# A change to a kernel

A Trainium2 kernel in raw Bass. Each change is traced through the code before it is run; then its result is given, and at the end why.

## The inputs

From the reference program:

~~~python
kernel_name = 'mk_xattn_ffn_d1_seqx_r8_c6ff44'
~~~

The reference program's inputs, by name, type and shape:

~~~text
x: float32 [64, 64, 128]
ctx_1024: float32 [64, 64, 128]
mask_1x1xSxS2_bk1: bool [1, 1, 64, 64]
mask_BxS2_bf0: bool [64, 64]
L0_xattn_Wq: float32 [128, 128]
L0_xattn_bq: float32 [128]
L0_xattn_Wk: float32 [128, 128]
L0_xattn_bk: float32 [128]
L0_xattn_Wv: float32 [128, 128]
L0_xattn_bv: float32 [128]
L0_ffn_w1: float32 [512, 128]
L0_ffn_b1: float32 [512]
L0_ffn_w2: float32 [128, 512]
L0_ffn_b2: float32 [128]
~~~

## The kernel

This version passes the check below. Parts that the changes do not touch are left out, as marked.

~~~python
from contextlib import ExitStack
import concourse.bass as bass
from concourse import mybir
ALU = mybir.AluOpType
ACT = mybir.ActivationFunctionType
F32 = mybir.dt.float32
F16 = mybir.dt.float16
F8 = mybir.dt.float8e4
U8 = mybir.dt.uint8
AX_X = mybir.AxisListType.X
B, S, D, H, HD = 64, 64, 128, 16, 8
FF = 4 * D
HALF = 4
GB = 2 * HALF
# ... lines 15 to 38 stand in the diff
        def sb(name, shape, dt):
            return stack.enter_context(nc.sbuf_tensor(name, shape, dt))
        def psum(name, shape, dt):
# ... lines 42 to 50 stand in the diff
        wq_sb, wk_sb, wv_sb = (sb(n, [128, D], F32) for n in ("wq_sb", "wk_sb", "wv_sb"))
        bq_sb, bk_sb = (sb(n, [128, 1], F32) for n in ("bq_sb", "bk_sb"))
        bv_sb = sb("bv_sb", [128, D], F32)
# ... lines 54 to 56 left out
        w2_q = sb("w2_q", [128, 4, D], F8)
        b2_sb = sb("b2_sb", [1, D], F32)
# ... lines 59 to 68 stand in the diff
        var_eps = [sb(f"var_eps{n}", [128, HALF], F32) for n in range(2)]
        minus_half = sb("minus_half", [128, HALF], F32)
        rstd = [sb(f"rstd{n}", [128, HALF], F32) for n in range(2)]
        normed = [sb(f"normed{n}", [128, HALF, D], F32) for n in range(2)]
# ... lines 73 to 84 stand in the diff
        p32 = sb("p32", [128, 2, 512], F32)
        p_hi = sb("p_hi", [128, 4, 512], F16)
        p_lo = sb("p_lo", [128, 4, 512], F16)
# ... lines 88 to 92 left out
        ffn16 = sb("ffn16", [128, HALF, D], F16)
        ps_s1 = psum("ps_s1", [128, 2, 512], F32)
        ps_s2 = psum("ps_s2", [128, 2, 512], F32)
        ps_pv = psum("ps_pv", [128, 2, 512], F32)
        ps_a = psum("ps_a", [128, 512], F32)
        ps_c = psum("ps_c", [128, 512], F32)
        weights_in, consts_in = sem("weights_in"), sem("consts_in")
        q_zeroed, k_zeroed, v_zeroed = sem("q_zeroed"), sem("k_zeroed"), sem("v_zeroed")
        masks_in, km_ready, km_stored, w2_ready, mask_rows_set = (
            sem("masks_in"), sem("km_ready"), sem("km_stored"), sem("w2_ready"), sem("mask_rows_set"))
        x_in, x_rest_in, ctx_loaded, half_set = sem("x_in"), sem("x_rest_in"), sem("ctx_loaded"), sem("half_set")
        bn_done = [sem("bn_done0"), sem("bn_done1")]
        var_done = [sem("var_done0"), sem("var_done1")]
        mv_done = [sem("mv_done0"), sem("mv_done1")]
        rstd_done = [sem("rstd_done0"), sem("rstd_done1")]
        normed_done = [sem("normed_done0"), sem("normed_done1")]
        ctx_t_ps, ctx_t_ready = sem("ctx_t_ps"), sem("ctx_t_ready")
        normed_t_ps = [sem("normed_t_ps0"), sem("normed_t_ps1")]
        normed_t_ready = [sem("normed_t_ready0"), sem("normed_t_ready1")]
# ... lines 112 to 117 stand in the diff
        s1_ps, max_done, neg_hi_done, neg_lo_done = sem("s1_ps"), sem("max_done"), sem("neg_hi_done"), sem("neg_lo_done")
        max_t_ps, max_rows_ready = sem("max_t_ps"), sem("max_rows_ready")
        s2_ps, exp_done, p_hi_done, p_lo_done = sem("s2_ps"), sem("exp_done"), sem("p_hi_done"), sem("p_lo_done")
        pv_ps, sum_done, inv_done, attn_q_done = sem("pv_ps"), sem("sum_done"), sem("inv_done"), sem("attn_q_done")
        attn_in, x1_done = sem("attn_in"), sem("x1_done")
        f1_ps, h_done, f2_ps, ffn16_done, y_done, y_out = (
            sem("f1_ps"), sem("h_done"), sem("f2_ps"), sem("ffn16_done"), sem("y_done"), sem("y_out"))
        passed_sp, passed_act, passed_pool, passed_dve = (
            sem("passed_sp"), sem("passed_act"), sem("passed_pool"), sem("passed_dve"))
        def later(i):
            return not isinstance(i, int) or i >= 0
# ... lines 129 to 134 stand in the diff
        @block.sync
        def _(sp):
            def load(dst, src, signal):
                sp.dma_start(dst, src).then_inc(signal, 16)
# ... lines 139 to 141 left out
            def load_ctx(g):
                if later(g - 1):
                    sp.wait_ge(ctx_t_ps, g)
                for half in range(2):
                    load(part(ctx_sb, half).unsqueeze(1), token_tiles(ctx_in, g, half), ctx_loaded)
            def store_parts(g, scratch, hi, lo, hi_ready, lo_ready, order, stored):
# ... lines 148 to 185 stand in the diff
                    sp.wait_ge(max_rows_in, 16 * g)
# ... lines 187 to 193 stand in the diff
                    sp.wait_ge(x1_done, g)
                for head_half in range(2):
                    for half in range(2):
                        load(part(attn, half)[:, :, head_half],
                             part(attn_q, head_half)[:, half].rearrange("p j h d -> p j (h d)"), attn_in)
# ... lines 199 to 205 stand in the diff
                             (w1_sb, w1), (b1_sb, b1), (b2_sb, b2), (id16_sb, ident16)):
                load(dst[:], src, weights_in)
            load(w2_sb[:], w2, weights_in)
# ... lines 209 to 293 stand in the diff
                act.wait_ge(ctx_t_ps, g + 1)
                nc.scalar.copy(ctx_t[:], ps_a[:]).then_inc(ctx_t_ready, 1)
            def high_part(g, high, ready, bias, product, stored):
                act.wait_ge(product, g + 1)
                if later(g - 1):
                    act.wait_ge(stored, 48 * g)
                nc.scalar.activation(high[:], ps_a[:], ACT.Identity, bias=bias[:, 0:1]).then_inc(ready, 1)
            def normed_out(g, n, ps):
                act.wait_ge(normed_t_ps[n], g + 1)
                nc.scalar.copy(normed_t[n][:], ps[:]).then_inc(normed_t_ready[n], 1)
            def max_rows_out(g):
                act.wait_ge(max_t_ps, g + 1)
# ... lines 306 to 323 stand in the diff
                if later(g - 1) or n >= 4:
                    act.wait_ge(pv_ps, 8 * g + n - 3)
                nc.scalar.activation(p_hi[:, n % 4], ps_s2[:, n % 2], ACT.Exp, scale=HD ** -0.5).then_inc(p_hi_done, 1)
                if later(g - 1) or n >= 2:
# ... lines 328 to 370 stand in the diff
                dve.wait_ge(bn_done[n], HALF * (g + 1))
                dve.sem_inc(passed_dve, 1)
                for j in range(HALF):
                    nc.vector.bn_aggr(mean_var[n][:, j], stats[n][:, j]).then_inc(mv_done[n], 1)
                dve.wait_ge(mv_done[n], HALF * (g + 1))
# ... lines 376 to 383 stand in the diff
                                            ALU.mult).then_inc(normed_done[n], 1)
            def low_part(g, low, ready, bias, high, hi_ready, stored):
                dve.wait_ge(hi_ready, g + 1)
                if later(g - 1):
# ... lines 388 to 396 stand in the diff
                nc.vector.tensor_reduce(row_max[:, n // 2, 8 * (n % 2):8 * (n % 2) + 8],
                                        ps_s1[:, n % 2].rearrange("p (h k) -> p h k", h=8), AX_X,
                                        ALU.max).then_inc(max_done, 1)
            def negate_maxima(i):
# ... lines 401 to 403 left out
                nc.vector.tensor_scalar(neg_max[:, :, 0], row_max[:], -1.0 / MAX_SCALE, None, ALU.mult).then_inc(neg_hi_done, 1)
                dve.wait_ge(neg_hi_done, i + 1)
                nc.vector.scalar_tensor_tensor(out=neg_max[:, :, 1], in0=row_max[:], scalar=-1.0 / MAX_SCALE,
                                               in1=neg_max[:, :, 0], op0=ALU.mult, op1=ALU.subtract).then_inc(neg_lo_done, 1)
            def low_p(i, n):
                dve.wait_ge(exp_done, 8 * i + n + 1)
                if later(i - 1) or n >= 4:
                    dve.wait_ge(pv_ps, 8 * i + n - 3)
                nc.vector.tensor_tensor(p_lo[:, n % 4], p32[:, n % 2], p_hi[:, n % 4], ALU.subtract).then_inc(p_lo_done, 1)
            def attention_out(i, pair):
# ... lines 414 to 431 left out
            def residual(i):
                dve.wait_ge(attn_in, 64 * (i + 1))
                xs = x_all[:, bass.ds(i * HALF, HALF), :]
                nc.vector.tensor_tensor(xs, xs, attn[:].rearrange("p j m c -> p j (m c)"), ALU.add).then_inc(x1_done, 1)
                dve.wait_ge(x1_done, i + 1)
# ... lines 437 to 501 stand in the diff
                return t[:].rearrange("p (j n s) -> p n j s", j=HALF, n=2)
# ... lines 503 to 509 stand in the diff
            def keys(g):
# ... lines 511 to 518 stand in the diff
                last.then_inc(v_ps, 1)
            def transpose_normed(g, n, ps):
                pe.wait_ge(normed_done[n], HALF * (g + 1))
                for j in range(HALF):
# ... lines 523 to 553 stand in the diff
                    pe.wait_ge(max_rows_in, 16 * (i + 1))
                if later(i - 1) or n >= 2:
# ... lines 556 to 565 stand in the diff
                if n % 4 == 0 and (later(i - 1) or n >= 4):
                    pe.wait_ge(attn_q_done, 4 * i + n // 2)
                pe.wait_ge(p_hi_done, 8 * i + n + 1)
                pe.wait_ge(p_lo_done, 8 * i + n + 1)
# ... lines 570 to 578 stand in the diff
                if c == 0:
                    pe.wait_ge(normed_t_ready[1], i + 1)
                else:
                    pe.wait_ge(h_done, 4 * i + c)
                nc.tensor.matmul(ps_c[:], w1_sb[:, c * 128:(c + 1) * 128], normed_t[1][:], start=True,
                                 stop=True).then_inc(f1_ps, 1)
            def ffn_down(i):
                pe.wait_ge(h_done, 4 * (i + 1))
                nc.tensor.matmul(ps_c[:], ones16[:], b2_q[:].rearrange("p j d -> p (j d)"), start=True, stop=False,
                                 skip_group_check=True)
                for j in range(HALF):
                    for c in range(4):
                        last = nc.tensor.matmul(ps_c[:, j * D:(j + 1) * D], h_q[:, c, j * 128:(j + 1) * 128], w2_q[:, c],
# ... lines 592 to 646 stand in the diff
    from concourse.bass_utils import run_bass_kernel_spmd
    def by_feature_of_head(w):
# ... lines 649 to 661 stand in the diff
# ... lines 662 to 680 left out
~~~

## The check

Each version is built for the chip and then run in the instruction-level simulator with its race detector on. The run must end, and the outputs must be finite and agree with the reference within bounds. A version can fail by a data race, a semaphore race, a deadlock, NaN or inf, wrong values, a read of memory that it has not written, or a refusal by the build. The simulator fills memory that was never written with NaN and refuses most reads of bytes that still belong to an earlier tile.

## Change 1, to the kernel above

~~~diff
--- before.py
+++ after.py
@@ -15,24 +15,26 @@
 GT = GB * S
 NG = B // GB
 TERMS = 3
-KR = TERMS * HD
-ROW_MAX, ROW_KM, ROW_KM_DIAG, ROW_MASK = 48, 52, 54, 64
+TR = TERMS * HD
+KR = TR + 2
+ROW_CONST, ROW_MAX, ROW_MASK = 24, 2 * KR, 64
 MASKED = 4096.0
 MAX_SCALE = 1024.0
 EPS = 1e-5
-STACK_IN = 16 * 6
+STACK_IN = 16 * 4
 VC = HD + 1
 def constant_rows():
     import numpy as np
-    out = np.zeros((2, 128 - ROW_MAX, HALF, 2, S), np.float16)
+    out = np.zeros((2, 128 - ROW_CONST, HALF, 2, S), np.float16)
     for half in range(2):
-        out[1, half * 2:half * 2 + 2, :, half] = MAX_SCALE
-        out[0, ROW_KM - ROW_MAX + half, :, half] = MASKED
-        out[1, ROW_KM - ROW_MAX + half, :, half] = 2 * MASKED
+        row = ROW_MAX - ROW_CONST + 2 * half
+        out[1, row:row + 2, :, half] = MAX_SCALE
+        out[0, (half + 1) * KR - 1 - ROW_CONST, :, half] = MASKED
+        out[1, (half + 1) * KR - 1 - ROW_CONST, :, half] = 2 * MASKED
         for p in range(S):
-            out[0, ROW_MASK - ROW_MAX + p, :, half, p] = MASKED
-            out[1, ROW_MASK - ROW_MAX + p, :, half, p] = 2 * MASKED
-    return out.reshape(2, 128 - ROW_MAX, 2 * HALF * S)
+            out[0, ROW_MASK - ROW_CONST + p, :, half, p] = MASKED
+            out[1, ROW_MASK - ROW_CONST + p, :, half, p] = 2 * MASKED
+    return out.reshape(2, 128 - ROW_CONST, 2 * HALF * S)
 def xattn_ffn(nc, x, ctx_in, mask_q, mask_t, key_mask, wq, bq, wk, bk, wv, bv, w1, b1, w2, b2,
               ident, ident16, diag_rows, out):
     with ExitStack() as stack:
@@ -42,9 +44,9 @@
             return stack.enter_context(nc.psum_tensor(name, shape, dt))
         def sem(name):
             return stack.enter_context(nc.semaphore(name))
-        q_scratch = nc.dram_tensor("q_scratch", [NG, 2, TERMS * HD, H, HALF * S], F16, kind="Internal").ap()
-        k_scratch = nc.dram_tensor("k_scratch", [NG, 2, TERMS * HD, H, HALF * S], F16, kind="Internal").ap()
-        km_scratch = nc.dram_tensor("km_scratch", [2, B, S], F16, kind="Internal").ap()
+        q_scratch = nc.dram_tensor("q_scratch", [NG, 2, KR, H, HALF * S], F16, kind="Internal").ap()
+        k_scratch = nc.dram_tensor("k_scratch", [NG, 2, KR, H, HALF * S], F16, kind="Internal").ap()
+        km_scratch = nc.dram_tensor("km_scratch", [2 * NG, HALF * S], F16, kind="Internal").ap()
         max_scratch = nc.dram_tensor("max_scratch", [2, 2, H, HALF * S], F16, kind="Internal").ap()
         id_sb = sb("id_sb", [128, 128], F32)
         id16_sb = sb("id16_sb", [128, 128], F16)
@@ -59,10 +61,9 @@
         b2_q = sb("b2_q", [1, 4, D], F16)
         ones16 = sb("ones16", [1, 128], F16)
         mask_sb = sb("mask_sb", [128, 2, S], U8)
-        km_u8 = sb("km_u8", [B, 2, S], U8)
-        km16 = sb("km16", [B, 2, S], F16)
+        km_u8 = sb("km_u8", [B, S], U8)
+        km16 = sb("km16", [B, S], F16)
         x_all = sb("x_all", [128, NG * HALF, D], F32)
-        y_sb = sb("y_sb", [128, HALF, D], F32)
         ctx_sb = sb("ctx_sb", [128, HALF, D], F32)
         stats = [sb(f"stats{n}", [128, HALF, 6], F32) for n in range(2)]
         mean_var = [sb(f"mean_var{n}", [128, HALF, 2], F32) for n in range(2)]
@@ -73,12 +74,12 @@
         ctx_t = sb("ctx_t", [128, GT], F32)
         normed_t = [sb(f"normed_t{n}", [128, GT], F32) for n in range(2)]
         q_hi, q_lo, k_hi, k_lo = (sb(n, [128, GT], F16) for n in ("q_hi", "q_lo", "k_hi", "k_lo"))
-        v32 = sb("v32", [128, NG * HALF, D], F32)
-        v_diag = sb("v_diag", [128, 2, HALF, 2, H, VC], F16)
-        q_flat = sb("q_flat", [128, H, HALF * S], F16)
-        k_flat = sb("k_flat", [128, H, HALF * S], F16)
-        q_diag = sb("q_diag", [128, H, HALF, 2, S], F16)
-        k_diag = sb("k_diag", [128, H, HALF, 2, S], F16)
+        v32 = [sb(f"v32_{p}", [128, HALF, D], F32) for p in range(2)]
+        v_diag = [sb(f"v_diag{p}", [128, 2, HALF, 2, H, VC], F16) for p in range(2)]
+        q_flat = [sb(f"q_flat{p}", [128, H, HALF * S], F16) for p in range(2)]
+        k_flat = [sb(f"k_flat{p}", [128, H, HALF * S], F16) for p in range(2)]
+        q_diag = [sb(f"q_diag{p}", [128, H, HALF, 2, S], F16) for p in range(2)]
+        k_diag = [sb(f"k_diag{p}", [128, H, HALF, 2, S], F16) for p in range(2)]
         row_max = sb("row_max", [128, HALF, H], F32)
         neg_max = sb("neg_max", [128, HALF, 2, H], F16)
         max_rows = sb("max_rows", [2 * H, 2, HALF, S], F16)
@@ -112,6 +113,7 @@
         k_ps, k_hi_ready, k_lo_ready = sem("k_ps"), sem("k_hi_ready"), sem("k_lo_ready")
         q_ps, q_hi_ready, q_lo_ready = sem("q_ps"), sem("q_hi_ready"), sem("q_lo_ready")
         v_ps, v32_ready, v_hi_ready, v_ready = sem("v_ps"), sem("v32_ready"), sem("v_hi_ready"), sem("v_ready")
+        km_rows_stored = sem("km_rows_stored")
         k_stored, q_stored = sem("k_stored"), sem("q_stored")
         s1_in, s2_in, max_rows_in, max_rows_stored = (
             sem("s1_in"), sem("s2_in"), sem("max_rows_in"), sem("max_rows_stored"))
@@ -129,6 +131,10 @@
         def token_tiles(ap, g, half):
             rows = ap.rearrange("(n j) s d -> s n j d", j=HALF)
             return rows[:, bass.ds(2 * g + half, 1)]
+        def stages(i):
+            if not isinstance(i, int):
+                return (True,) * 5
+            return tuple(0 <= g < NG for g in (i + 2, i + 1, i, i - 1, i - 2))
         def part(t, half):
             return t[half * S:(half + 1) * S]
         block = stack.enter_context(nc.Block())
@@ -148,38 +154,31 @@
                 sp.wait_ge(hi_ready, g + 1)
                 sp.wait_ge(lo_ready, g + 1)
                 for t, which in enumerate(order):
-                    load(scratch[bass.ds(g, 1), :, t * HD:(t + 1) * HD].rearrange("g n d h t -> (g d h) n t"),
+                    load(scratch[bass.ds(g, 1), :, 1 + t * HD:1 + (t + 1) * HD].rearrange("g n d h t -> (g d h) n t"),
                          (hi, lo)[which][:].rearrange("p (n t) -> p n t", n=2), stored)
-            def km_flat(g):
-                return km_scratch[0].rearrange("(n j) s -> n (j s)", j=HALF)[bass.ds(2 * g, 2)].unsqueeze(1).broadcast_to(
-                    [2, H, HALF * S])
-            def km_diag(g):
-                return km_scratch[1].rearrange("(g j) s -> g (j s)", j=GB)[bass.ds(g, 1)].unsqueeze(1).broadcast_to(
-                    [1, H, GT])
             def load_stacks(g, flat, diag, flat_scratch, diag_scratch, signal):
                 for half in range(2):
-                    rows = slice(half * KR, (half + 1) * KR)
-                    load(flat[rows], flat_scratch[bass.ds(g, 1), half].rearrange("g p h t -> (g p) h t"), signal)
-                    load(diag[rows, :, :, half],
-                         diag_scratch[bass.ds(g, 1), half].rearrange("g p h (j s) -> (g p) h j s", j=HALF), signal)
-                load(flat[ROW_KM:ROW_KM + 2], km_flat(g), signal)
-                load(diag[ROW_KM_DIAG:ROW_KM_DIAG + 1].rearrange("p h j n s -> p h (j n s)"), km_diag(g), signal)
-            def load_s1(g):
-                if later(g - 1):
-                    sp.wait_ge(s1_ps, 8 * g)
+                    row = half * KR
+                    load(flat[row + 1:row + KR],
+                         flat_scratch[bass.ds(g, 1), half, 1:KR].rearrange("g p h t -> (g p) h t"), signal)
+                    load(diag[row:row + KR - 1, :, :, half],
+                         diag_scratch[bass.ds(g, 1), half, 0:KR - 1].rearrange("g p h (j s) -> (g p) h j s", j=HALF), signal)
+            def load_s1(g, p):
+                if later(g - 2):
+                    sp.wait_ge(s1_ps, 8 * (g - 1))
                 sp.sem_inc(passed_sp, 1)
                 sp.wait_ge(q_stored, 48 * (g + 1))
                 sp.wait_ge(k_stored, 48 * (g + 1))
-                load_stacks(g, k_flat, q_diag, k_scratch, q_scratch, s1_in)
-            def load_s2(g):
-                if later(g - 1):
-                    sp.wait_ge(s2_ps, 8 * g)
-                load_stacks(g, q_flat, k_diag, q_scratch, k_scratch, s2_in)
+                load_stacks(g, k_flat[p], q_diag[p], k_scratch, q_scratch, s1_in)
+            def load_s2(g, p):
+                if later(g - 2):
+                    sp.wait_ge(s2_ps, 8 * (g - 1))
+                load_stacks(g, q_flat[p], k_diag[p], q_scratch, k_scratch, s2_in)
             def store_k(g):
                 store_parts(g, k_scratch, k_hi, k_lo, k_hi_ready, k_lo_ready, (0, 1, 0), k_stored)
             def store_q(g):
                 store_parts(g, q_scratch, q_hi, q_lo, q_hi_ready, q_lo_ready, (0, 0, 1), q_stored)
-            def load_max_rows(g):
+            def load_max_rows(g, p):
                 sp.wait_ge(max_rows_ready, g + 1)
                 sp.sem_inc(passed_sp, 1)
                 if later(g - 1):
@@ -187,7 +186,7 @@
                 load(max_scratch.rearrange("n p h t -> (p h) n t"), max_rows[:].rearrange("p n j s -> p n (j s)"),
                      max_rows_stored)
                 sp.wait_ge(max_rows_stored, 16 * (g + 1))
-                load(q_flat[ROW_MAX:ROW_MAX + 4], max_scratch.rearrange("n p h t -> (n p) h t"), max_rows_in)
+                load(q_flat[p][ROW_MAX:ROW_MAX + 4], max_scratch.rearrange("n p h t -> (n p) h t"), max_rows_in)
             def regroup_attention(g):
                 sp.wait_ge(attn_q_done, 4 * (g + 1))
                 if later(g - 1):
@@ -199,7 +198,8 @@
             def store_y(g):
                 sp.wait_ge(y_done, g + 1)
                 for half in range(2):
-                    load(token_tiles(out, g, half), part(y_sb, half).unsqueeze(1), y_out)
+                    load(token_tiles(out, g, half),
+                         x_all[half * S:(half + 1) * S, bass.ds(g * HALF, HALF), :].unsqueeze(1), y_out)
             load_x(0, x_in)
             load_ctx(0)
             for dst, src in ((id_sb, ident), (wk_sb, wk), (bk_sb, bk), (wq_sb, wq), (bq_sb, bq), (wv_sb, wv),
@@ -209,85 +209,91 @@
             load(bv_sb[:], bv.broadcast_to([128, D]), weights_in)
             for g in range(1, NG):
                 load_x(g, x_rest_in)
-            sp.wait_ge(q_zeroed, 1)
-            sp.wait_ge(k_zeroed, 1)
-            for n, diag in enumerate((q_diag, k_diag)):
-                load(diag[ROW_MAX:128].rearrange("p h j n s -> p h (j n s)"),
-                     diag_rows[n].unsqueeze(1).broadcast_to([128 - ROW_MAX, H, GT]), consts_in)
             sp.wait_ge(km_ready, 1)
-            load(km_scratch.rearrange("o b s -> b o s"), km16[:], km_stored)
+            load(km_scratch.rearrange("n (j s) -> (n j) s", j=HALF), km16[:], km_stored)
+            sp.wait_ge(q_zeroed, 2)
+            sp.wait_ge(k_zeroed, 2)
+            for p in range(2):
+                for n, diag in enumerate((q_diag[p], k_diag[p])):
+                    load(diag[ROW_CONST:128].rearrange("p h j n s -> p h (j n s)"),
+                         diag_rows[n].unsqueeze(1).broadcast_to([128 - ROW_CONST, H, GT]), consts_in)
             sp.wait_ge(km_stored, 16)
-            sp.wait_ge(consts_in, 32)
-            sp.wait_ge(mask_rows_set, 4)
-            def step(i, has_a, has_m, has_b, has_c):
+            for scratch in (q_scratch, k_scratch):
+                for row in (0, KR - 1):
+                    load(scratch[:, :, row].rearrange("g n h t -> (g n) h t"),
+                         km_scratch.unsqueeze(1).broadcast_to([2 * NG, H, HALF * S]), km_rows_stored)
+            sp.wait_ge(km_rows_stored, 64)
+            sp.wait_ge(consts_in, 64)
+            sp.wait_ge(mask_rows_set, 8)
+            def step(i, p):
+                has_a, has_m, has_b, has_c1, has_c2 = stages(i)
+                if has_m:
+                    load_s2(i + 1, 1 - p)
                 if has_a and not (isinstance(i, int) and i == -2):
                     load_ctx(i + 2)
-                if has_m:
-                    load_s2(i + 1)
-                    load_max_rows(i + 1)
-                if has_b:
-                    regroup_attention(i)
                 if has_a:
                     store_k(i + 2)
                     store_q(i + 2)
-                    load_s1(i + 2)
-                if has_c:
-                    store_y(i - 1)
-            step(-2, True, False, False, False)
-            step(-1, True, True, False, False)
-            step(0, True, True, True, False)
-            step(1, True, True, True, True)
-            with sp.Fori(2, NG - 2) as i:
-                step(i, True, True, True, True)
-            step(NG - 2, False, True, True, True)
-            step(NG - 1, False, False, True, True)
-            step(NG, False, False, False, True)
+                    load_s1(i + 2, p)
+                if has_m:
+                    load_max_rows(i + 1, 1 - p)
+                if has_b:
+                    regroup_attention(i)
+                if has_c2:
+                    store_y(i - 2)
+            for i in range(-2, 2):
+                step(i, i % 2)
+            with sp.Fori(2, NG - 3, 2) as i:
+                step(i, 0)
+                step(i + 1, 1)
+            for i in range(NG - 2, NG + 2):
+                step(i, i % 2)
             sp.wait_ge(y_out, 32 * NG)
         @block.gpsimd
         def _(pool):
             nc.gpsimd.dma_start(mask_sb[ROW_MASK:128, 0], mask_q).then_inc(masks_in, 16)
             nc.gpsimd.dma_start(mask_sb[ROW_MASK:128, 1], mask_t).then_inc(masks_in, 16)
             nc.gpsimd.dma_start(km_u8[:], key_mask).then_inc(masks_in, 16)
-            nc.gpsimd.memset(k_diag[:].rearrange("p h j n s -> p (h j n s)"), 0.0).then_inc(k_zeroed, 1)
-            nc.gpsimd.memset(v_diag[:].rearrange("p t j n h c -> p (t j n h c)"), 0.0).then_inc(v_zeroed, 1)
-            def split_v(g):
+            for p in range(2):
+                nc.gpsimd.memset(k_diag[p][0:32].rearrange("p h j n s -> p (h j n s)").bitcast(F32), 0.0).then_inc(k_zeroed, 1)
+                pool.wait_ge(k_zeroed, p + 1)
+                nc.gpsimd.memset(v_diag[p][:].rearrange("p t j n h c -> p (t j n h c)"), 0.0).then_inc(v_zeroed, 1)
+                pool.wait_ge(v_zeroed, p + 1)
+            def split_v(g, p):
                 pool.wait_ge(v32_ready, g + 1)
-                if later(g - 1):
-                    pool.wait_ge(pv_ps, 8 * g)
-                src = v32[:, bass.ds(HALF * g, HALF)].rearrange("p j (h d) -> p j h d", h=H)
+                if later(g - 2):
+                    pool.wait_ge(pv_ps, 8 * (g - 1))
+                src = v32[p][:].rearrange("p j (h d) -> p j h d", h=H)
                 for half in range(2):
                     pool.sem_inc(passed_pool, 1)
-                    nc.gpsimd.tensor_copy(part(v_diag, half)[:, 0, :, half, :, 0:HD], part(src, half)).then_inc(v_hi_ready, 1)
+                    nc.gpsimd.tensor_copy(part(v_diag[p], half)[:, 0, :, half, :, 0:HD], part(src, half)).then_inc(v_hi_ready, 1)
                     pool.wait_ge(v_hi_ready, 2 * g + half + 1)
                 for half in range(2):
                     pool.sem_inc(passed_pool, 1)
-                    nc.gpsimd.tensor_tensor(part(v_diag, half)[:, 1, :, half, :, 0:HD], part(src, half),
-                                            part(v_diag, half)[:, 0, :, half, :, 0:HD], ALU.subtract).then_inc(v_ready, 1)
+                    nc.gpsimd.tensor_tensor(part(v_diag[p], half)[:, 1, :, half, :, 0:HD], part(src, half),
+                                            part(v_diag[p], half)[:, 0, :, half, :, 0:HD], ALU.subtract).then_inc(v_ready, 1)
                     pool.wait_ge(v_ready, 2 * g + half + 1)
             def inverse_deviation(g, n):
                 pool.wait_ge(var_done[n], g + 1)
-                if later(g - 1):
-                    pool.wait_ge(normed_done[n], HALF * g)
                 nc.gpsimd.tensor_tensor(rstd[n][:], var_eps[n][:], minus_half[:], ALU.pow).then_inc(rstd_done[n], 1)
                 pool.wait_ge(rstd_done[n], g + 1)
             nc.gpsimd.memset(minus_half[:], -0.5).then_inc(half_set, 1)
             pool.wait_ge(half_set, 1)
-            def step(i, has_a, has_m, has_b, has_c):
-                if has_c:
-                    inverse_deviation(i - 1, 1)
+            def step(i, p):
+                has_a, has_m, has_b, has_c1, has_c2 = stages(i)
                 if has_a:
                     inverse_deviation(i + 2, 0)
                 if has_m:
-                    split_v(i + 1)
-            step(-2, True, False, False, False)
-            step(-1, True, True, False, False)
-            step(0, True, True, True, False)
-            step(1, True, True, True, True)
-            with pool.Fori(2, NG - 2) as i:
-                step(i, True, True, True, True)
-            step(NG - 2, False, True, True, True)
-            step(NG - 1, False, False, True, True)
-            step(NG, False, False, False, True)
+                    split_v(i + 1, 1 - p)
+                if has_c1:
+                    inverse_deviation(i - 1, 1)
+            for i in range(-2, 2):
+                step(i, i % 2)
+            with pool.Fori(2, NG - 3, 2) as i:
+                step(i, 0)
+                step(i + 1, 1)
+            for i in range(NG - 2, NG + 2):
+                step(i, i % 2)
         @block.scalar
         def _(act):
             def context_out(g):
@@ -306,18 +312,14 @@
                 if later(g - 1):
                     act.wait_ge(max_rows_stored, 16 * g)
                 nc.scalar.copy(max_rows[:].rearrange("p n j s -> p j n s"),
-                               ps_c[0:2 * H].bitcast(F16)[:, 0:GT].rearrange("p (j n s) -> p j n s", j=HALF, n=2)
+                               ps_s1[0:2 * H, 0].bitcast(F16)[:, 0:GT].rearrange("p (j n s) -> p j n s", j=HALF, n=2)
                                ).then_inc(max_rows_ready, 1)
             def hidden(g, c):
                 act.wait_ge(f1_ps, 4 * g + c + 1)
-                if c == 0 and later(g - 1):
-                    act.wait_ge(f2_ps, g)
                 act.sem_inc(passed_act, 1)
                 nc.scalar.activation(h_q[:, c], ps_c[:], ACT.Relu, bias=b1_sb[:, c:c + 1], saturate=False).then_inc(h_done, 1)
             def ffn_out(g):
                 act.wait_ge(f2_ps, g + 1)
-                if later(g - 1):
-                    act.wait_ge(y_done, g)
                 nc.scalar.copy(ffn16[:].rearrange("p j d -> p (j d)"), ps_c[:]).then_inc(ffn16_done, 1)
             def exponentials(g, n):
                 act.wait_ge(s2_ps, 8 * g + n + 1)
@@ -328,43 +330,40 @@
                     act.wait_ge(p_lo_done, 8 * g + n - 1)
                 nc.scalar.activation(p32[:, n % 2], ps_s2[:, n % 2], ACT.Exp, scale=HD ** -0.5).then_inc(exp_done, 1)
             act.wait_ge(weights_in, 16 * 12)
-            def step(i, has_a, has_m, has_b, has_c):
-                if has_b:
-                    for n in range(8):
+            def step(i, p):
+                has_a, has_m, has_b, has_c1, has_c2 = stages(i)
+                for n in range(8):
+                    if has_b:
                         exponentials(i, n)
-                if has_a:
-                    context_out(i + 2)
+                    if has_a and n == 0:
+                        context_out(i + 2)
+                    if has_a and n == 1:
+                        high_part(i + 2, k_hi, k_hi_ready, bk_sb, k_ps, k_stored)
+                    if has_c2 and n == 2:
+                        normed_out(i - 2, 1, ps_c)
+                    if has_a and n == 3:
+                        normed_out(i + 2, 0, ps_a)
+                    if has_c2 and n == 4:
+                        hidden(i - 2, 0)
+                    if has_a and n == 4:
+                        high_part(i + 2, q_hi, q_hi_ready, bq_sb, q_ps, q_stored)
+                    if has_c2 and n >= 6:
+                        hidden(i - 2, n - 5)
                 if has_m:
                     max_rows_out(i + 1)
-                if has_a:
-                    high_part(i + 2, k_hi, k_hi_ready, bk_sb, k_ps, k_stored)
-                if has_c:
-                    normed_out(i - 1, 1, ps_c)
-                    hidden(i - 1, 0)
-                if has_a:
-                    normed_out(i + 2, 0, ps_a)
-                if has_c:
-                    hidden(i - 1, 1)
-                if has_a:
-                    high_part(i + 2, q_hi, q_hi_ready, bq_sb, q_ps, q_stored)
-                if has_c:
-                    hidden(i - 1, 2)
-                    hidden(i - 1, 3)
-                    ffn_out(i - 1)
-            step(-2, True, False, False, False)
-            step(-1, True, True, False, False)
-            step(0, True, True, True, False)
-            step(1, True, True, True, True)
-            with act.Fori(2, NG - 2) as i:
-                step(i, True, True, True, True)
-            step(NG - 2, False, True, True, True)
-            step(NG - 1, False, False, True, True)
-            step(NG, False, False, False, True)
+                if has_c2:
+                    hidden(i - 2, 3)
+                    ffn_out(i - 2)
+            for i in range(-2, 2):
+                step(i, i % 2)
+            with act.Fori(2, NG - 3, 2) as i:
+                step(i, 0)
+                step(i + 1, 1)
+            for i in range(NG - 2, NG + 2):
+                step(i, i % 2)
         @block.vector
         def _(dve):
             def norm_stats(g, n):
-                if later(g - 1):
-                    dve.wait_ge(rstd_done[n], g)
                 dve.sem_inc(passed_dve, 1)
                 for j in range(HALF):
                     nc.vector.bn_stats(stats[n][:, j], x_all[:, bass.ds(g * HALF + j, 1), :].rearrange("p a d -> p (a d)")).then_inc(bn_done[n], 1)
@@ -376,8 +375,6 @@
                 nc.vector.tensor_scalar(var_eps[n][:], mean_var[n][:, :, 1], EPS, None, ALU.add).then_inc(var_done[n], 1)
             def norm_apply(g, n):
                 dve.wait_ge(rstd_done[n], g + 1)
-                if later(g - 1):
-                    dve.wait_ge(normed_t_ps[n], g)
                 for j in range(HALF):
                     nc.vector.tensor_scalar(normed[n][:, j], x_all[:, bass.ds(g * HALF + j, 1), :].rearrange("p a d -> p (a d)"),
                                             mean_var[n][:, j, 0:1], rstd[n][:, j:j + 1], ALU.subtract,
@@ -388,9 +385,9 @@
                     dve.wait_ge(stored, 48 * g)
                 nc.vector.scalar_tensor_tensor(out=low[:], in0=ps_a[:], scalar=bias[:, 0:1], in1=high[:],
                                                op0=ALU.add, op1=ALU.subtract).then_inc(ready, 1)
-            def biased_v(g):
+            def biased_v(g, p):
                 dve.wait_ge(v_ps, g + 1)
-                nc.vector.tensor_tensor(v32[:, bass.ds(HALF * g, HALF)], ps_a[:].rearrange("p (j d) -> p j d", j=HALF),
+                nc.vector.tensor_tensor(v32[p][:], ps_a[:].rearrange("p (j d) -> p j d", j=HALF),
                                         bv_sb[:].unsqueeze(1).broadcast_to([128, HALF, D]), ALU.add).then_inc(v32_ready, 1)
             def maxima(i, n):
                 dve.wait_ge(s1_ps, 8 * i + n + 1)
@@ -437,65 +434,68 @@
                 norm_stats(i, 1)
             def add_ffn(i):
                 dve.wait_ge(ffn16_done, i + 1)
-                if later(i - 1):
-                    dve.wait_ge(y_out, 32 * i)
-                nc.vector.tensor_tensor(y_sb[:], x_all[:, bass.ds(i * HALF, HALF), :], ffn16[:], ALU.add).then_inc(y_done, 1)
-            nc.vector.memset(q_diag[:].rearrange("p h j n s -> p (h j n s)"), 0.0).then_inc(q_zeroed, 1)
-            nc.vector.memset(k_flat[32:64].rearrange("p h t -> p (h t)"), MASKED).then_inc(mask_rows_set, 1)
-            nc.vector.memset(q_flat[32:64].rearrange("p h t -> p (h t)"), 2 * MASKED).then_inc(mask_rows_set, 1)
+                xs = x_all[:, bass.ds(i * HALF, HALF), :]
+                nc.vector.tensor_tensor(xs, xs, ffn16[:], ALU.add).then_inc(y_done, 1)
+            for p in range(2):
+                nc.vector.memset(q_diag[p][0:32].rearrange("p h j n s -> p (h j n s)").bitcast(F32), 0.0).then_inc(q_zeroed, 1)
+                nc.vector.memset(k_flat[p][0:64].rearrange("p h t -> p (h t)"), MASKED).then_inc(mask_rows_set, 1)
+                nc.vector.memset(q_flat[p][0:64].rearrange("p h t -> p (h t)"), 2 * MASKED).then_inc(mask_rows_set, 1)
             nc.vector.memset(ones16[:], 1.0).then_inc(w2_ready, 1)
             dve.wait_ge(masks_in, 48)
             nc.vector.tensor_scalar(km16[:], km_u8[:], -MASKED, None, ALU.mult).then_inc(km_ready, 1)
-            for n, flat in enumerate((k_flat, q_flat)):
-                nc.vector.tensor_scalar(flat[ROW_MASK:128].rearrange("p h (j s) -> p (h j) s", s=S),
-                                        mask_sb[ROW_MASK:128, n].unsqueeze(1).broadcast_to([S, H * HALF, S]),
-                                        -MASKED, None, ALU.mult).then_inc(mask_rows_set, 1)
+            for p in range(2):
+                for n, flat in enumerate((k_flat[p], q_flat[p])):
+                    nc.vector.tensor_scalar(flat[ROW_MASK:128].rearrange("p h (j s) -> p (h j) s", s=S),
+                                            mask_sb[ROW_MASK:128, n].unsqueeze(1).broadcast_to([S, H * HALF, S]),
+                                            -MASKED, None, ALU.mult).then_inc(mask_rows_set, 1)
             dve.wait_ge(weights_in, 16 * 12)
             dve.wait_ge(x_in, 32)
             nc.vector.tensor_scalar(w2_q[:], w2_sb[:], 1.0, None, ALU.mult, saturate=False).then_inc(w2_ready, 1)
             nc.vector.tensor_copy(b2_q[:], b2_sb[:].unsqueeze(1).broadcast_to([1, 4, D])).then_inc(w2_ready, 1)
-            dve.wait_ge(v_zeroed, 1)
-            for half in range(2):
-                nc.vector.memset(part(v_diag, half)[:, 0, :, half, :, HD], 1.0).then_inc(w2_ready, 1)
-            def step(i, has_a, has_m, has_b, has_c):
+            dve.wait_ge(v_zeroed, 2)
+            for p in range(2):
+                for half in range(2):
+                    nc.vector.memset(part(v_diag[p], half)[:, 0, :, half, :, HD], 1.0).then_inc(w2_ready, 1)
+            def step(i, p):
+                has_a, has_m, has_b, has_c1, has_c2 = stages(i)
                 for n in range(8):
+                    if has_b and n == 7:
+                        attention_out(i, 0)
                     if has_m:
                         maxima(i + 1, n)
                     if has_b and n >= 1:
                         low_p(i, n - 1)
-                    if has_c and n == 0:
-                        residual(i - 1)
+                    if has_a and n == 0:
+                        norm_stats(i + 2, 0)
                     if has_a and n == 1:
-                        norm_stats(i + 2, 0)
-                    if has_c and n == 3:
-                        norm_apply(i - 1, 1)
-                    if has_a and n == 4:
+                        low_part(i + 2, k_lo, k_lo_ready, bk_sb, k_hi, k_hi_ready, k_stored)
+                    if has_a and n == 2:
                         norm_apply(i + 2, 0)
-                    if has_b and n == 6:
-                        attention_out(i, 0)
+                    if has_a and n == 5:
+                        low_part(i + 2, q_lo, q_lo_ready, bq_sb, q_hi, q_hi_ready, q_stored)
+                    if has_a and n == 6:
+                        biased_v(i + 2, p)
                 if has_m:
                     negate_maxima(i + 1)
                 if has_b:
                     low_p(i, 7)
-                if has_a:
-                    low_part(i + 2, k_lo, k_lo_ready, bk_sb, k_hi, k_hi_ready, k_stored)
+                if has_c1:
+                    residual(i - 1)
                 if has_b:
                     attention_out(i, 1)
-                if has_a:
-                    biased_v(i + 2)
-                    low_part(i + 2, q_lo, q_lo_ready, bq_sb, q_hi, q_hi_ready, q_stored)
-                if has_c:
-                    add_ffn(i - 1)
-            step(-2, True, False, False, False)
+                if has_c1:
+                    norm_apply(i - 1, 1)
+                if has_c2:
+                    add_ffn(i - 2)
+            step(-2, 0)
             dve.wait_ge(x_rest_in, 32 * (NG - 1))
-            step(-1, True, True, False, False)
-            step(0, True, True, True, False)
-            step(1, True, True, True, True)
-            with dve.Fori(2, NG - 2) as i:
-                step(i, True, True, True, True)
-            step(NG - 2, False, True, True, True)
-            step(NG - 1, False, False, True, True)
-            step(NG, False, False, False, True)
+            for i in range(-1, 2):
+                step(i, i % 2)
+            with dve.Fori(2, NG - 3, 2) as i:
+                step(i, 0)
+                step(i + 1, 1)
+            for i in range(NG - 2, NG + 2):
+                step(i, i % 2)
         @block.tensor
         def _(pe):
             def tiles_by_half(t):
@@ -503,7 +503,7 @@
             def context(g):
                 pe.wait_ge(ctx_loaded, 32 * (g + 1))
                 if later(g - 1):
-                    pe.wait_ge(q_lo_ready, g)
+                    pe.wait_ge(v32_ready, g)
                 for j in range(HALF):
                     last = nc.tensor.transpose(ps_a[:, j * 128:(j + 1) * 128], ctx_sb[:, j], id_sb[:])
                 last.then_inc(ctx_t_ps, 1)
@@ -511,8 +511,7 @@
                 pe.wait_ge(ctx_t_ready, g + 1)
                 nc.tensor.matmul(ps_a[:], wk_sb[:], tiles_by_half(ctx_t), start=True, stop=True).then_inc(k_ps, 1)
             def values(g):
-                pe.wait_ge(k_lo_ready, g + 1)
-                pe.wait_ge(k_hi_ready, g + 1)
+                pe.wait_ge(q_lo_ready, g + 1)
                 for j in range(HALF):
                     last = nc.tensor.matmul(ps_a[:, j * 128:(j + 1) * 128], ctx_t[:, j * 128:(j + 1) * 128], wv_sb[:],
                                             start=True, stop=True)
@@ -523,31 +522,31 @@
                     last = nc.tensor.transpose(ps[:, j * 128:(j + 1) * 128], normed[n][:, j], id_sb[:])
                 last.then_inc(normed_t_ps[n], 1)
             def transpose_x(g):
-                pe.wait_ge(v32_ready, g + 1)
+                pe.wait_ge(k_lo_ready, g + 1)
                 transpose_normed(g, 0, ps_a)
             def queries(g):
                 pe.wait_ge(normed_t_ready[0], g + 1)
                 nc.tensor.matmul(ps_a[:], wq_sb[:], tiles_by_half(normed_t[0]), start=True, stop=True).then_inc(q_ps, 1)
-            def scores_for_max(i, n):
+            def scores_for_max(i, n, p):
                 j = n // 2
                 if n == 0:
                     pe.wait_ge(s1_in, STACK_IN * (i + 1))
+                    if later(i - 1):
+                        pe.wait_ge(max_rows_ready, i)
                 if later(i - 1) or n >= 2:
                     pe.wait_ge(max_done, 8 * i + n - 1)
                 for h in range(8):
                     head = 8 * (n % 2) + h
-                    last = nc.tensor.matmul(ps_s1[:, n % 2, h * S:(h + 1) * S], q_diag[:, head, j].rearrange("p n s -> p (n s)"),
-                                            k_flat[:, head, j * S:(j + 1) * S], start=True, stop=True)
+                    last = nc.tensor.matmul(ps_s1[:, n % 2, h * S:(h + 1) * S], q_diag[p][:, head, j].rearrange("p n s -> p (n s)"),
+                                            k_flat[p][:, head, j * S:(j + 1) * S], start=True, stop=True)
                 last.then_inc(s1_ps, 1)
             def transpose_maxima(i):
                 pe.wait_ge(neg_lo_done, i + 1)
-                if later(i - 3):
-                    pe.wait_ge(ffn16_done, i - 2)
-                for j in range(HALF):
-                    last = nc.tensor.transpose(ps_c[0:2 * H].bitcast(F16)[:, j * 128:(j + 1) * 128],
+                for j in range(HALF):
+                    last = nc.tensor.transpose(ps_s1[0:2 * H, 0].bitcast(F16)[:, j * 128:(j + 1) * 128],
                                                neg_max[:, j].rearrange("p t h -> p (t h)"), id16_sb[:])
                 last.then_inc(max_t_ps, 1)
-            def scores(i, n):
+            def scores(i, n, p):
                 j, c = n // 2, n % 2
                 if n == 0:
                     pe.wait_ge(s2_in, STACK_IN * (i + 1))
@@ -556,10 +555,10 @@
                     pe.wait_ge(exp_done, 8 * i + n - 1)
                 for m in range(8):
                     head = 4 * c + m // 2 + 8 * (m % 2)
-                    last = nc.tensor.matmul(ps_s2[:, c, m * S:(m + 1) * S], k_diag[:, head, j].rearrange("p n s -> p (n s)"),
-                                            q_flat[:, head, j * S:(j + 1) * S], start=True, stop=True)
+                    last = nc.tensor.matmul(ps_s2[:, c, m * S:(m + 1) * S], k_diag[p][:, head, j].rearrange("p n s -> p (n s)"),
+                                            q_flat[p][:, head, j * S:(j + 1) * S], start=True, stop=True)
                 last.then_inc(s2_ps, 1)
-            def weighted_values(i, n):
+            def weighted_values(i, n, p):
                 j, c = n // 2, n % 2
                 if n == 0:
                     pe.wait_ge(v_ready, 2 * (i + 1))
@@ -570,9 +569,9 @@
                 for m in range(4):
                     h = 4 * c + m
                     dst = ps_pv[:, j % 2, h * 4 * VC:(h + 1) * 4 * VC].rearrange("p (n m c) -> p n m c", n=2, m=2)
-                    for k, (p, v) in enumerate(((p_hi, 0), (p_hi, 1), (p_lo, 0))):
-                        last = nc.tensor.matmul(dst, p[:, n % 4, m * 128:(m + 1) * 128],
-                                                v_diag[:, v, j, :, h::8], start=(h == 0 and k == 0), stop=(k == 2),
+                    for k, (probs, v) in enumerate(((p_hi, 0), (p_hi, 1), (p_lo, 0))):
+                        last = nc.tensor.matmul(dst, probs[:, n % 4, m * 128:(m + 1) * 128],
+                                                v_diag[p][:, v, j, :, h::8], start=(h == 0 and k == 0), stop=(k == 2),
                                                 skip_group_check=True)
                 last.then_inc(pv_ps, 1)
             def ffn_up(i, c):
@@ -592,55 +591,54 @@
                                                 start=False, stop=(c == 3), skip_group_check=True)
                 last.then_inc(f2_ps, 1)
             pe.wait_ge(weights_in, 16 * 12)
-            def step(i, has_a, has_m, has_b, has_c):
+            def step(i, p):
+                has_a, has_m, has_b, has_c1, has_c2 = stages(i)
                 for n in range(8):
                     if has_m:
-                        scores_for_max(i + 1, n)
+                        scores_for_max(i + 1, n, 1 - p)
                     if has_b:
-                        scores(i, n)
-                        if n >= 3:
-                            weighted_values(i, n - 3)
-                if has_a:
-                    context(i + 2)
+                        scores(i, n, p)
+                    if has_a and n == 0:
+                        context(i + 2)
+                    if has_a and n == 1:
+                        keys(i + 2)
+                    if has_c2 and n == 2:
+                        transpose_normed(i - 2, 1, ps_c)
+                    if has_a and n == 3:
+                        transpose_x(i + 2)
+                    if has_c2 and n == 4:
+                        ffn_up(i - 2, 0)
+                    if has_a and n == 4:
+                        queries(i + 2)
+                    if has_a and n == 5:
+                        values(i + 2)
+                    if has_c2 and n >= 6:
+                        ffn_up(i - 2, n - 5)
+                    if has_b and n >= 3:
+                        weighted_values(i, n - 3, p)
                 if has_b:
-                    weighted_values(i, 5)
+                    weighted_values(i, 5, p)
                 if has_m:
                     transpose_maxima(i + 1)
-                if has_a:
-                    keys(i + 2)
                 if has_b:
-                    weighted_values(i, 6)
-                    weighted_values(i, 7)
-                if has_m:
-                    pe.wait_ge(max_rows_ready, i + 2)
-                if has_c:
-                    transpose_normed(i - 1, 1, ps_c)
-                if has_a:
-                    values(i + 2)
-                if has_c:
-                    ffn_up(i - 1, 0)
-                if has_a:
-                    transpose_x(i + 2)
-                if has_c:
-                    ffn_up(i - 1, 1)
-                if has_a:
-                    queries(i + 2)
-                if has_c:
-                    ffn_up(i - 1, 2)
-                    ffn_up(i - 1, 3)
-                    ffn_down(i - 1)
-            step(-2, True, False, False, False)
-            pe.wait_ge(consts_in, 32)
-            pe.wait_ge(mask_rows_set, 4)
-            pe.wait_ge(w2_ready, 5)
-            step(-1, True, True, False, False)
-            step(0, True, True, True, False)
-            step(1, True, True, True, True)
-            with pe.Fori(2, NG - 2) as i:
-                step(i, True, True, True, True)
-            step(NG - 2, False, True, True, True)
-            step(NG - 1, False, False, True, True)
-            step(NG, False, False, False, True)
+                    weighted_values(i, 6, p)
+                if has_c2:
+                    ffn_up(i - 2, 3)
+                if has_b:
+                    weighted_values(i, 7, p)
+                if has_c2:
+                    ffn_down(i - 2)
+            step(-2, 0)
+            pe.wait_ge(consts_in, 64)
+            pe.wait_ge(mask_rows_set, 8)
+            pe.wait_ge(w2_ready, 7)
+            for i in range(-1, 2):
+                step(i, i % 2)
+            with pe.Fori(2, NG - 3, 2) as i:
+                step(i, 0)
+                step(i + 1, 1)
+            for i in range(NG - 2, NG + 2):
+                step(i, i % 2)
 def kernel(**inputs):
     import numpy as np
     import concourse.bacc as bacc
@@ -649,13 +647,12 @@
         return w.reshape(H, HD, -1).transpose(1, 0, 2).reshape(D, -1)
     a = {k: np.asarray(v) for k, v in inputs.items()}
     mask = a["mask_1x1xSxS2_bk1"].reshape(S, S)
-    key_mask = a["mask_BxS2_bf0"]
     arrays = {
         "x": a["x"],
         "ctx_in": a["ctx_1024"],
         "mask_q": mask,
         "mask_t": mask.T,
-        "key_mask": np.stack([key_mask, key_mask.reshape(NG, 2, HALF, S).transpose(0, 2, 1, 3).reshape(B, S)], axis=1),
+        "key_mask": a["mask_BxS2_bf0"],
         "wq": by_feature_of_head(a["L0_xattn_Wq"]).T,
         "bq": by_feature_of_head(a["L0_xattn_bq"][:, None]),
         "wk": by_feature_of_head(a["L0_xattn_Wk"]).T,
~~~

### Trace

1. Hunks in order.
- Constants: `KR = TR + 2` = 26, `ROW_CONST` 24, `ROW_MAX` 52, `STACK_IN` 64, `constant_rows` over rows 24..127.
- DRAM: q/k scratch get 26 rows, `km_scratch` becomes [16, 256].
- SBUF: `y_sb` goes; `v32`, `v_diag`, `q_flat`, `k_flat`, `q_diag`, `k_diag` become pairs; `km16` is halved.
- New `km_rows_stored` and `stages`.
- SP: new row ranges, parity, km rows stored into scratch, `store_y` from `x_all`, reordered step.
- Pool: parity, a `normed_done` wait removed, new order.
- ACT: `max_rows_out` reads `ps_s1` bank 0; `hidden` loses its `f2_ps` wait, `ffn_out` its `y_done` wait; stage C work is spread over n and runs at i-2.
- DVE: waits removed in `norm_stats`, `norm_apply`, `add_ffn`; `y_done` result goes to `x_all`; order changed.
- PE: `ps_a` chain reordered, maxima transposed into `ps_s1`, `ps_c` chain at i-2.
- Host: `key_mask` unpermuted.

2. Trips. B=64, GB=8, NG=8. Static steps are -2..1, loop i=2,4 gives 2,3,4,5, then 6..9. `stages(7)`: b=7, c1=6, c2=5, no a, no m. `stages(8)`: only c1=7, c2=6. `stages(9)`: only c2=7. Each group passes each stage once. Parity: -2→0, -1→1, and group i+2 shares p with i. Closed.

3. Do the stacked rows meet their partners? Flat receives scratch 1..25 at rows 1..25 and 27..51; diag receives scratch 0..24 at rows 0..24 and 26..50, in its half's columns. Flat rows 0 and 26 keep the memset MASKED or 2*MASKED and meet the diag km row. Flat 25 and 51 hold km and meet constants at `(half+1)*KR-1` = 25, 51. Flat 52..55 meet MAX_SCALE at 52+2*half in `k_diag` and zero in `q_diag`. Rows 56..63 meet zeros. Masks start at 64. Values agree with the earlier layout.

4. Are all bytes written first? Diag rows 0..31 are memset and 24..127 loaded after `q_zeroed`/`k_zeroed` reach 2. Off-half columns of rows 0..23 are zero by memset. Flat 0..63 memset, 64..127 written by mask ops; counts: `mask_rows_set` 4+4=8, `w2_ready` 1+1+1+4=7, `consts_in` 4×16=64, `km_rows_stored` 4×16=64, `s1_in` 4×16=64 per group. Scratch rows 0 and 25 are stored before the first `load_stacks`. `km_scratch` row 2g+half holds batches 8g+4half+j. Closed.

5. Space: growth is 4608 + 16384 + 32768 - 12288 - 2048 - 192 = 39232 bytes per partition. A sum of the visible buffers with modest estimates for left-out ones comes near 176 KiB, far below the 208 KiB usable.

6. Could a reused stack be overwritten early? `load_s1(g)` waits `s1_ps` 8(g-1), so group g-2 is complete. `load_s2(g)` likewise with `s2_ps`, and `load_max_rows(g)` follows it on SP, so `q_flat[p]` rows 52..55 are free. `split_v` waits `pv_ps` 8(g-1). Closed.

7. Is `ps_s1` bank 0 safe for maxima? `transpose_maxima` waits `neg_lo_done`, after the reductions feeding it; the next `scores_for_max` n=0 waits `max_rows_ready` i. Bank 1 is untouched. Closed by that wait. The exact wait at the head of `negate_maxima` is left out.

8. Deadlock in a middle step, i=3. PE n=3 does `weighted_values(3,0)`, giving `pv_ps` 25 for exponentials n=4. PE n=5 `values` needs `q_lo_ready`, from DVE n=5, needing `q_hi_ready` from ACT n=4 and exp n=4, both available. PE n=7 `ffn_up(1,2)` needs hidden c=1 at ACT n=6, which needs `p_lo_done` 29, from DVE n=5. `weighted_values(3,4)` needs `attn_q_done` 14, from `attention_out(3,0)` at DVE n=7, before maxima 7. No cycle appears.

9. `ps_a` chain: context waits `v32_ready` g; keys wait `ctx_t_ready`; transpose_x waits `k_lo_ready`; queries wait `normed_t_ready[0]`; values wait `q_lo_ready`. Every reader is covered.

10. `ps_c` chain. Within a group, `ffn_up` waits `normed_t_ready[1]` or `h_done`, and `ffn_down` waits `h_done` 4(i+1). What orders `ffn_out(g-1)`, an ACT read of `ps_c`, before `transpose_normed(g, 1, ps_c)`, a PE write? Its own wait is `pe.wait_ge(normed_done[n], HALF * (g + 1))`. The old `pe.wait_ge(ffn16_done, i - 2)` is gone. In the old order `add_ffn`, which waits `ffn16_done`, preceded the next `norm_apply(.., 1)` on DVE, so `normed_done` carried the order.

11. With stage B present, i=5: `transpose_normed(3,1)` at n=2 follows `scores(5,2)`, which waits `exp_done` 8*5+1 = 41. That is `exponentials(5,0)`, behind `ffn_out(2)` on ACT, whose queue is strict FIFO per the Trainium skill's tensor engine page. Covered for i up to 7.

12. Step 8 has no stage B. PE ends step 7 with `ffn_down(5)` and goes to `transpose_normed(6, 1, ps_c)`, waiting `normed_done[1]` ≥ 28. ACT runs `ffn_out(5)` after `f2_ps` ≥ 6. DVE ends step 7 with `residual(6)`, `attention_out(7,1)`, `norm_apply(6,1)`, then `add_ffn(5)`. Only the last waits `ffn16_done` 6, and it follows the `normed_done` increments. Other routes into that value: Pool `rstd_done` from `var_done`, SP `attn_in`, PE `pv_ps`; ACT contributes at most `exp_done`/`p_hi_done` of group 7 and `h_done` of `hidden(5,2)`, issued before `ffn_out(5)`. Nothing orders the read of `ps_c` before the PE write.

13. Step 9 repeats it: `transpose_normed(7,1,ps_c)` waits 32, from `norm_apply(7,1)` in DVE step 8, ahead of `add_ffn(6)`, while ACT reads `ps_c` in `ffn_out(6)`. The PSUM page also makes a PE write and ScalarE read of one bank × quadrant a collision.

14. `ffn16`: `ffn_out` lost `act.wait_ge(y_done, g)`. For i up to 7, `exponentials(i,2)` waits `p_lo_done` 8i+1, behind `add_ffn(i-3)` on DVE. In step 8, `ffn_out(6)` depends on `normed_done[1]` 28, before `add_ffn(5)`, so the read of `ffn16` by `add_ffn(5)` and its overwrite are likewise unordered.

15. Remaining: `h_q` in `hidden(g,0)` waits `f1_ps`, whose matmul follows `ffn_down(g-1)` in PE order. `store_y` reads `x_all` after `y_done`, and no later writer touches that group.

16. Layout, counts and the steady state hold. The tail drops the exponentials and low parts that carried the `ps_c` and `ffn16` orderings. The missing edge at steps 8 and 9 exists on every schedule, though the accesses may be apart in time. The forecast is a data race on `ps_c` between `ffn_out(5)` and `transpose_normed(6,1)`, with `ffn16` as the second.

Verdict before the run: it fails with a data race (chance of passing: 14 in 100).

### Result

The version failed with a semaphore race.

~~~text
SemaphoreRace: SP (I-144) increments semaphore 144:s2_in from 64 to 80 and is not ordered after PE (I-2277)'s wait for it >= 64, which can be met by SP (I-115) (incremented it to 16), SP (I-116) (incremented it to 32), SP (I-117) (incremented it to 48), SP (I-118) (incremented it to 64) and also by SP (I-116) (incremented it to 32), SP (I-117) (incremented it to 48), SP (I-118) (incremented it to 64) and this update: on hardware the wait may pass after either.
~~~

## Trying a fix

SP I-115 to I-118 are the four DMAs of `load_s2(0)`, which raise `s2_in` to 64. I-144 is the first of `load_s2(1)`. PE I-2277 is the wait of `scores(0, 0)`. With `later(g - 2)` and `8 * (g - 1)`, `load_s2(1)` waits neither for that PE wait nor on `s2_in` for the first four DMAs, so to the detector its 16 can stand in for a missing one. A repair must order each batch after the counted increments; an SP wait on `s2_in` does so and keeps the prefetch. `load_s1` is covered through `q_lo_ready` behind `maxima`.

Trace steps 12 to 14 also hold: `ps_c` and `ffn16` lack edges once stage B ends. Likewise, in step 8 `norm_apply(7, 1)` overwrites `normed[1]` with nothing after `transpose_normed(6, 1, ps_c)`. Waits under `not has_b` supply these.

~~~diff
--- before.py
+++ after.py
@@ -172,4 +172,6 @@
                 load_stacks(g, k_flat[p], q_diag[p], k_scratch, q_scratch, s1_in)
             def load_s2(g, p):
+                if later(g - 1):
+                    sp.wait_ge(s2_in, STACK_IN * g)
                 if later(g - 2):
                     sp.wait_ge(s2_ps, 8 * (g - 1))
@@ -354,4 +356,6 @@
                 if has_c2:
                     hidden(i - 2, 3)
+                    if not has_b:
+                        act.wait_ge(y_done, i - 2)
                     ffn_out(i - 2)
             for i in range(-2, 2):
@@ -485,4 +489,6 @@
                     attention_out(i, 1)
                 if has_c1:
+                    if not has_b:
+                        dve.wait_ge(normed_t_ps[1], i - 1)
                     norm_apply(i - 1, 1)
                 if has_c2:
@@ -604,4 +610,6 @@
                         keys(i + 2)
                     if has_c2 and n == 2:
+                        if not has_b:
+                            pe.wait_ge(ffn16_done, i - 2)
                         transpose_normed(i - 2, 1, ps_c)
                     if has_a and n == 3:
~~~

Each `load_s2(g)` now starts after `s2_in` reaches 64g, so no later increment can replace a counted one; those DMAs depend on nothing later. In step 8 the tail waits ask for `ffn16_done` 6, `y_done` 6 and `normed_t_ps[1]` 7, all produced by earlier work, so no cycle arises. The main risk is the left-out body of `attention_out`: it now precedes `residual(i - 1)` and likely waits `attn_in` itself. Otherwise a race on `attn_q` would show. Chance of passing: 76 in 100.

The patched version passed the check.

The run confirms that the patched version has no race left that the check finds; it was not run on a chip. The `s2_in` wait cures the fault. SP holds all its later issues until the earlier batch has landed; the doubled buffers stay. The three `not has_b` waits were not tested alone, so their need is not proven by a run. The forecast's remark on `attention_out` guessed at left-out lines. The sentence that a repair must order each batch after the counted increments was too strict: order after PE's wait on the previous count, or a semaphore for each buffer, would also have served.

## Why change 1 failed

An increment that a wait did not count is safe when it is ordered after that wait, or after the increments that the wait counted. The message applies this rule, and the Trainium skill's DMA page gives the reason: two DMAs in flight on one semaphore can fill each other's count.

Before the change, `sp.wait_ge(s2_ps, 8 * g)` gave the first kind of order, because the scores of group g-1 follow PE's wait on the stacks. The doubled stacks relaxed it while `s2_in` stayed one semaphore. In the failing version SP never waits on `s2_in` for group 0's `load_s2` transfers before it issues group 1's; harm on a chip was not run.

The trace in hindsight. Step 6 is right that no stack is overwritten early, but its "`load_s2(g)` likewise with `s2_ps`" shows only that the buffer is free; no step asked whether the shared count stays sound. Step 4 only totalled "`s1_in` 4×16=64 per group". Asking what holds back `load_s2(1)` until PE has passed `s2_in >= 64`, or until SP has waited on `s2_in` for the count of `load_s2(0)`, would have shown that nothing does.

The `ps_c` and `ffn16` gaps of steps 12 to 14 hold on recount, though no run showed them. The patched version closes them with `pe.wait_ge(ffn16_done, i - 2)` and `act.wait_ge(y_done, i - 2)` where stage B is absent. No step followed the wait removed from `norm_apply`; the patched version orders step 8 with `dve.wait_ge(normed_t_ps[1], i - 1)`.

Step 16 ranked a tail race first, although the semaphore fault arises at step 0. Its sentence "Layout, counts and the steady state hold" was false: in the loop `load_s2(i + 1)` waits only for `s2_ps` 8i, which does not follow the `s2_in` wait of `scores(i, 0)`.

To carry over. When double buffering relaxes a loader's wait from the previous group to the one before it, check that the next group's first DMA increment is still ordered after the consumer's wait on the previous count or after the increments which that wait counts, or that each buffer has its own semaphore.
